# A change to a kernel

A Trainium2 kernel in raw Bass. Each change is traced through the code before it is run; then its result is given, and at the end why.

## The inputs

From the reference program:

~~~python
kernel_name = 'mk_perceiver_d2_seqx_r2_9aad09'
~~~

The reference program's inputs, by name, type and shape:

~~~text
x: float32 [16, 64, 512]
ctx_512: float32 [16, 1601, 256]
L0_xattn_Wq: float32 [512, 512]
L0_xattn_bq: float32 [512]
L0_xattn_Wk: float32 [256, 512]
L0_xattn_bk: float32 [512]
L0_xattn_Wv: float32 [256, 512]
L0_xattn_bv: float32 [512]
L0_xattn_Wo: float32 [512, 512]
L0_xattn_bo: float32 [512]
L0_attn_W_logA: float32 [16, 1, 32]
L0_attn_b_logA: float32 [16, 1]
L0_attn_W_XBC: float32 [16, 160, 32]
L0_attn_b_XBC: float32 [16, 160]
L0_attn_W_gate: float32 [16, 32, 32]
L0_attn_b_gate: float32 [16, 32]
L0_attn_W_out: float32 [512, 512]
L0_attn_b_out: float32 [512]
L0_ffn_router_w: float32 [16, 512]
L0_ffn_router_b: float32 [16]
L0_ffn_w1: float32 [2048, 512]
L0_ffn_b1: float32 [2048]
L0_ffn_w2: float32 [512, 2048]
L0_ffn_b2: float32 [512]
L1_xattn_Wq: float32 [512, 512]
L1_xattn_bq: float32 [512]
L1_xattn_Wk: float32 [256, 512]
L1_xattn_bk: float32 [512]
L1_xattn_Wv: float32 [256, 512]
L1_xattn_bv: float32 [512]
L1_attn_Wq: float32 [512, 64]
L1_attn_Wk: float32 [512, 64]
L1_attn_Wv: float32 [512, 512]
L1_ffn_w_gate: float32 [1536, 512]
L1_ffn_w_up: float32 [1536, 512]
L1_ffn_w_down: float32 [512, 1536]
~~~

## The kernel

This version passes the check below. Parts that the changes do not touch are left out, as marked.

~~~python
from contextlib import ExitStack
import numpy as np
import concourse.bass as bass
from concourse import mybir
F32 = mybir.dt.float32
BF16 = mybir.dt.bfloat16
I16 = mybir.dt.int16
U16 = mybir.dt.uint16
ALU = mybir.AluOpType
ACT = mybir.ActivationFunctionType
AX = mybir.AxisListType.X
P = 128
B, L, D = 16, 64, 512
TOK = B * L
NT = TOK // P
KD = D // P
NK, CD = 1601, 256
KC = CD // P
H, DH = 16, D // 16
# ... lines 20 to 24 left out
QW = 401
QUARTERS = [(0, QW)] + [(QW + (QW - 1) * c, QW - 1) for c in range(3)]
# ... lines 27 to 29 left out
NROW = 4
ROWS = P // NROW
# ... lines 32 to 39 left out
class Kit:
    def __init__(self, nc, d, out):
        self.nc, self.d, self.out = nc, d, out
        self.used = []
# ... lines 44 to 49 stand in the diff
        self.scratch = {n: nc.dram_tensor(f"parts_{n}", (P, 2, WCOLS), BF16, kind="Internal").ap()
                        for n in Dequant.MATRICES}
    def sb(self, ctx, name, shape, dt=F32):
        return ctx.enter_context(self.nc.sbuf_tensor(name, shape, dt))
    def ps(self, ctx, name, shape, dt=F32):
        return ctx.enter_context(self.nc.psum_tensor(name, shape, dt))
    def sem(self, ctx, name):
        self.used.append(self.nc.alloc_semaphore(name=name))
# ... lines 58 to 68 stand in the diff
            pe.matmul(bank[:, 0:2 * P], pattern[:, 0:P], pattern, start=True, stop=True)
    def clear_semaphores(self):
# ... lines 71 to 73 left out
class Norm:
    def __init__(self, k, ctx, name, x, ident, banks, xT, loaded=None, xhat=None, split=None, home=None):
        self.split = split
        self.x, self.ident, self.banks, self.xT = x, ident, banks, xT
        self.loaded = loaded
        if home is None:
            self.stats = k.sb(ctx, name + "_stats", [P, NT, 6]) if loaded else k.stats
# ... lines 81 to 99 left out
    def small_on_vector(self, dve):
        before = NT if self.loaded else 0
# ... lines 102 to 118 left out
        dve.tensor_scalar(u, u, -0.5, 1.5, ALU.mult, ALU.add).then_inc(self.s_var, 1)
# ... lines 120 to 129 left out
    def turn_on_tensor(self, pe, t, ready=None):
        pe.wait_ge(*(ready or (self.s_hat, t + 1)))
        if t >= len(self.banks):
            pe.wait_ge(self.s_xT, t - len(self.banks) + 1)
        for j in range(KD):
            last = pe.transpose(self.banks[t % len(self.banks)][:, j * P:(j + 1) * P],
                                self.xhat[:, t, j * P:(j + 1) * P], self.ident[:])
        last.then_inc(self.s_turned, 1)
    def on_scalar(self, nc, act):
        self.root_on_scalar(nc, act)
        for t in range(NT):
            self.turned_on_scalar(nc, act, t)
    def root_on_scalar(self, nc, act):
        act.wait_ge(self.s_var, 1)
        nc.scalar.activation(self.small[:, 1, :], self.small[:, 0, :], ACT.Sqrt).then_inc(self.s_root, 1)
    def turned_on_scalar(self, nc, act, t):
        act.wait_ge(self.s_turned, t + 1)
        for dst in (self.xT,) if self.split is None else (self.xT, self.split[0]):
# ... lines 148 to 155 stand in the diff
                              ALU.subtract).then_inc(self.s_low, 1)
class SharedNorm(Norm):
    HALF = NT // 2
# ... lines 159 to 166 left out
    def wait_turned(self, eng, tiles):
        eng.wait_ge(self.s_xT, sum(t < tiles for t in self.BY_SCALAR))
        eng.wait_ge(self.s_xT_dve, sum(t < tiles for t in self.BY_VECTOR))
    def turn_on_tensor(self, pe, t):
        if t < self.HALF:
            pe.wait_ge(self.s_hat, t + 1)
        else:
            pe.wait_ge(self.s_hat_act, t - self.HALF + 1)
        if t >= len(self.banks):
            self.wait_turned(pe, t - len(self.banks) + 1)
        for j in range(KD):
            last = pe.transpose(self.banks[t % len(self.banks)][:, j * P:(j + 1) * P],
                                self.xhat[:, t, j * P:(j + 1) * P], self.ident[:])
        last.then_inc(self.s_turned, 1)
    def on_scalar(self, nc, act):
        self.root_on_scalar(nc, act)
        act.wait_ge(self.s_shift, 1)
        for t in range(self.HALF, NT):
            nc.scalar.activation(self.xhat[:, t, :], self.x[:, t, :], ACT.Identity, bias=self.shift[:, t:t + 1],
                                 scale=self.rstd[:, t, :]).then_inc(self.s_hat_act, 1)
        for t in self.BY_SCALAR:
            act.wait_ge(self.s_turned, t + 1)
            nc.scalar.copy(self.xT[:, :, t * P:(t + 1) * P],
                           self.banks[t % len(self.banks)][:].rearrange("p (j n) -> p j n", j=KD)).then_inc(self.s_xT, 1)
# ... lines 191 to 199 left out
PROJ = []
# ... lines 201 to 246 left out
def cross0_batches(k, ident, tri, low, qT, wk, wv, bk, catT, bvT, wo):
    nc, d = k.nc, k.d
    with ExitStack() as ctx:
# ... lines 250 to 261 left out
        last = kT[:, 0].rearrange("p s m n -> p (s m n)").bitcast(F32)
# ... lines 263 to 284 left out
        picks = pT[:].rearrange("p u h t n -> p (u h t n)")[:, 0:H * P].rearrange("p (h n) -> p h n", h=H)
# ... lines 286 to 289 left out
        s_x = [k.sem(ctx, f"q0_x_in{n}") for n in range(2)]
# ... lines 291 to 297 left out
        s_kept = k.sem(ctx, "q0_picks_kept")
# ... lines 299 to 303 left out
        norm = Norm(k, ctx, "q0", x, ident, quarter[0:2], xT, lambda t: (s_x[t // 4], 16), xhat=x, home=norm_home)
# ... lines 305 to 333 left out
        ctxT = d["ctxT"].rearrange("b (j p) n -> p b j n", p=P)
# ... lines 335 to 342 left out
        def _(sp):
            def load_chunk(b, c, ready):
# ... lines 345 to 348 left out
                n0, n = QUARTERS[c]
# ... lines 350 to 496 left out
        def _(pe):
# ... lines 498 to 500 left out
            def project(n, b_next, g):
                kind, c, m = PROJ[n]
# ... lines 503 to 507 left out
                for i, (hl_w, src, j) in enumerate(steps):
                    if kind == "K":
                        w0 = WKW * m + ROWS * (-turned(c) % NROW)
                        n0, w = QW * c, QUARTERS[c][1]
# ... lines 512 to 517 left out
            def scores_of(b, p):
                par = b % 2
# ... lines 520 to 526 left out
                for i, (hq, hk) in enumerate(((0, 0), (1, 0), (0, 1))):
                    for c, (n0, w) in enumerate(QUARTERS):
                        for u in range(2):
                            a = 2 * (p % 2) + u
                            rows = slice(ROWS * ((a + turned(c)) % NROW), ROWS * ((a + turned(c)) % NROW) + ROWS)
# ... lines 532 to 565 left out
            def folded(b, g):
# ... lines 567 to 574 left out
                for n in range(4):
                    for r in range(2):
                        for h in range(2):
                            pair = (NPAIR * b + 2 * n + r) % NINV
                            rows = slice(L * r + DH * h, L * r + DH * h + DH)
# ... lines 580 to 622 left out
        def _(act):
            def project_hi(n, par, g):
                kind, c, m = PROJ[n]
                act.wait_ge(ring_full, g + 1)
                if kind == "K":
                    n0, w = QW * c, QUARTERS[c][1]
# ... lines 629 to 680 left out
        def _(dve):
# ... lines 682 to 685 left out
            def project_hi(n, par, g):
                kind, c, m = PROJ[n]
                dve.wait_ge(ring_full, g + 1)
                if kind == "K":
                    n0, w = QW * c, QUARTERS[c][1]
# ... lines 691 to 696 left out
            def project_lo(n, par, g):
                kind, c, m = PROJ[n]
                dve.wait_ge(hi_done, g + 1)
                if kind == "K":
                    n0, w = QW * c, QUARTERS[c][1]
# ... lines 702 to 746 left out
            for n, (m, c) in enumerate(qgroups):
# ... lines 748 to 750 left out
                rows = qT[:, 8 * c:8 * c + 8, :, m, :]
                part = qf[:, n % 2, :].rearrange("p (b q) -> p b q", q=L)
# ... lines 753 to 763 left out
            for b, plan in enumerate(PLANS):
                for p in range(len(plan)):
# ... lines 766 to 777 left out
                    for e, g, vector in ring_events(b, p):
# ... lines 779 to 787 left out
                        elif e[0] in ("tile", "bias"):
# ... lines 789 to 797 left out
                            for n, done in ((0, hi_done), (D // 2, ring_free)):
                                w = slice(n, n + D // 2)
                                dve.tensor_tensor(to[:, w], ring[g % RING][:, w], to_add[:, w], ALU.add).then_inc(done, 1)
# ... lines 801 to 811 left out
def state_space(k, ident, tri, x):
    nc, d = k.nc, k.d
    with ExitStack() as ctx:
        xT = k.sb(ctx, "m_xT", [P, KD, TOK])
# ... lines 816 to 823 left out
        bX = k.sb(ctx, "m_bX", [P, D])
# ... lines 825 to 831 stand in the diff
        xb = k.sb(ctx, "m_xb", [P, 2, D])
        gT = k.sb(ctx, "m_gT", [P, KD, TOK])
        la3 = k.sb(ctx, "m_la", [P, NT, 64 + H])
        la = k.sb(ctx, "m_la_sum", [P, NT, H])
        cum3 = k.sb(ctx, "m_cum3", [P, TOK], BF16)
        minus3 = k.sb(ctx, "m_minus3", [P, TOK], BF16)
        ident_b = k.sb(ctx, "m_ident_b", [P, P], BF16)
# ... lines 839 to 846 stand in the diff
        spare = xT[:].rearrange("p j n -> p (j n)")
# ... lines 848 to 851 left out
        s_fhi = k.sem(ctx, "m_fw_high")
# ... lines 853 to 859 stand in the diff
        s_pf = k.sem(ctx, "m_p_free")
        s_x = k.sem(ctx, "m_x_full")
# ... lines 862 to 869 left out
        s_cumT = k.sem(ctx, "m_cumT_done")
# ... lines 871 to 876 left out
        s_xo = k.sem(ctx, "m_xo")
        s_out = k.sem(ctx, "m_out")
        norm = Norm(k, ctx, "m", x, ident, banks[0:2], xT)
# ... lines 880 to 886 left out
                "p b (g n) -> p b g n", g=2)
# ... lines 888 to 893 stand in the diff
            for i in range(16):
# ... lines 895 to 898 left out
                pool.tensor_tensor(fw_parts[:, u, 0], fw[:, u], zero[:].broadcast_to([P, 1024]), ALU.add).then_inc(s_fhi, 1)
# ... lines 900 to 902 left out
        def _(sp):
# ... lines 904 to 909 left out
            for dst, n in ((bB, "L0_attn_bB"), (bC, "L0_attn_bC")):
# ... lines 911 to 921 stand in the diff
                if i < 8:
                    src = d["L0_ffn_w1"].rearrange("(j p) n -> p j n", p=P)[:, i // 2, 1024 * (i % 2):1024 * (i % 2) + 1024]
                    sp.dma_start(fw[:, i % 2], src).then_inc(s_fw[i % 2], 16)
# ... lines 925 to 930 stand in the diff
            for i in range(16):
                for h, done in ((0, s_fhi), (1, s_flo)):
                    sp.wait_ge(done, i + 1)
                    src = fw_parts[:, i % 2, h].rearrange("p (q n) -> p q n", q=2)
# ... lines 935 to 938 left out
                    sp.dma_start(to, src).then_inc(s_fout[i % 2], 16)
# ... lines 940 to 944 left out
        def _(pe):
            def inputs(t):
# ... lines 947 to 953 left out
                last.then_inc(s_x, 1)
# ... lines 955 to 967 left out
            for n, (w, g, c) in enumerate(steps):
# ... lines 969 to 978 left out
                if n == 2:
                    pe.wait_ge(s_la3, 3)
                    for t in range(NT):
                        last = pe.matmul(banks[4 + t // 4][part_rows, P * (t % 4):P * (t % 4) + P], la3[:, t, :], tri[:],
                                         start=True, stop=True)
                    last.then_inc(s_c, 1)
                if n >= GATE_FROM:
                    if n == GATE_FROM:
                        pe.wait_ge(s_cumT, 12)
# ... lines 988 to 994 stand in the diff
                t, g = units[n]
# ... lines 996 to 1005 left out
            for n, (t, g) in enumerate(units):
                tile = slice(t * P, (t + 1) * P)
# ... lines 1008 to 1017 stand in the diff
                    products(n - 2)
                for a in range(4):
                    half = NS * ((a + t // 4) % 2)
                    r = slice(half, half + NS)
                    last = pe.matmul(banks[2 + 2 * (n % 2) + a % 2][:, P * (a // 2):P * (a // 2) + P],
                                     bT[r, 2 * g + a // 2, tile],
                                     cT[r, 2 * g + a // 2, tile], start=True, stop=True)
# ... lines 1025 to 1060 left out
        def _(dve):
            norm.on_vector(dve)
            dve.wait_ge(s_w, 16 * 6)
            for t in range(NT):
# ... lines 1065 to 1067 left out
                dve.tensor_tensor(xb[:, t % 2, :].rearrange("p (b g n) -> p b g n", b=2, g=2), projected(t)[:, :, :, 0:P],
                                  bX[:].rearrange("p (b g n) -> p b g n", b=2, g=2), ALU.add).then_inc(s_xb, 1)
                dve.tensor_tensor(la[:, t, :].rearrange("p (b g n) -> p b g n", b=2, g=2), projected(t)[:, :, :, P:XA],
                                  bA[:].rearrange("p (b g n) -> p b g n", b=2, g=2), ALU.add).then_inc(s_la, 1)
            dve.wait_ge(s_la, NT)
            dve.wait_ge(s_zero, 1)
            for n in range(3):
                dve.tensor_copy(la3[:, :, 32 * n:32 * n + H], la[:]).then_inc(s_la3, 1)
            dve.tensor_copy(ident_b[:], ident[:]).then_inc(s_bar, 1)
            dve.tensor_scalar(barred[:], tri[:].unsqueeze(1).broadcast_to([P, 4, P]), -BARRED, BARRED,
                              ALU.mult, ALU.add).then_inc(s_bar, 1)
            dve.wait_ge(s_c, 1)
            for n in range(2):
                c, sums = slice(512 * n, 512 * n + 512), banks[4 + n][part_rows, :]
                mid, low_ = slice(32, 32 + H), slice(64, 64 + H)
                dve.tensor_copy(cum3[part_rows, c], sums).then_inc(s_cumT, 1)
                dve.wait_ge(s_cumT, 6 * n + 1)
                dve.tensor_tensor(rest[part_rows, c], sums, cum3[part_rows, c], ALU.subtract).then_inc(s_cumT, 1)
                dve.wait_ge(s_cumT, 6 * n + 2)
                dve.tensor_copy(middle[part_rows, c], rest[part_rows, c]).then_inc(s_cumT, 1)
                dve.tensor_copy(cum3[mid, c], rest[mid, c]).then_inc(s_cumT, 1)
                dve.wait_ge(s_cumT, 6 * n + 3)
                dve.tensor_tensor(cum3[low_, c], rest[low_, c], middle[low_, c], ALU.subtract).then_inc(s_cumT, 1)
                dve.wait_ge(s_cumT, 6 * n + 5)
                dve.tensor_scalar(minus3[part_rows, c], cum3[part_rows, c], -1.0, None, ALU.mult).then_inc(s_cumT, 1)
            dve.wait_ge(s_b, 16 * 5)
            for n in range(2 * KD):
# ... lines 1095 to 1100 stand in the diff
                dve.tensor_tensor(yg[:, g, t * P:(t + 1) * P], banks[6 + n % 2][:, 0:P],
                                  gT[:, g, t * P:(t + 1) * P], ALU.mult).then_inc(s_yg, 1)
            def mixed(n):
# ... lines 1104 to 1107 left out
                for r in range(2):
                    last = dve.tensor_tensor(mix[:, n % 2, r::2, :], dec[:, n % 2, r::2, :],
                                             banks[2 + 2 * (n % 2) + r][:, 0:2 * P].rearrange("p (a i) -> p a i", a=2),
                                             ALU.mult)
                last.then_inc(s_mix, 1)
            for n, (t, g) in enumerate(units):
# ... lines 1114 to 1121 stand in the diff
                dve.wait_ge(s_xo, NT)
                dve.wait_ge(s_o, t + 1)
                dve.tensor_tensor(x[:, t, :], x[:, t, :], banks[6 + t % 2][:], ALU.add).then_inc(s_out, 1)
# ... lines 1125 to 1130 left out
def block_ffn(k, ident, x, wqk, bqk):
    nc, d = k.nc, k.d
    with ExitStack() as ctx:
# ... lines 1134 to 1160 left out
        banks = [k.ps(ctx, f"f_bank{n}", [P, 512]) for n in range(8)]
# ... lines 1162 to 1178 left out
        s_xo = k.sem(ctx, "f_x_bias")
# ... lines 1180 to 1183 left out
        norm = Norm(k, ctx, "f", x, ident, banks[0:2], xT, xhat=xhat, split=(xs[:, 0], xs[:, 1]))
# ... lines 1185 to 1187 left out
        AHEAD = 4
# ... lines 1189 to 1222 left out
        def _(pe):
            def routed(t):
                pe.wait_ge(norm.s_xT, t + 1)
                for j in range(KD):
                    last = pe.matmul(banks[2 + 4 * (t // 4)][:, NB * (t % 4):NB * (t % 4) + NB], xT[:, j, t * P:(t + 1) * P], rw[:, j, :],
                                     start=(j == 0), stop=(j == KD - 1))
                if t % 4 == 3:
                    last.then_inc(s_r, 1)
# ... lines 1231 to 1239 stand in the diff
                if c == 0 and blk % 4 == 0:
                    pe.wait_ge(w1_in[blk // 4], 16)
                if blk == 0:
                    pe.wait_ge(norm.s_low, 4 * c + 4)
                if n in (4, 5):
                    pe.wait_ge(s_v[n - 4], 1)
                if n >= 6:
                    pe.wait_ge(s_masked, n - 5)
                for i, (hw, hx) in enumerate(TERMS):
                    for j in range(KD):
                        pe.matmul(hidden_banks[n % 6][:], w1[:, blk // 4, hw, j, blk % 4 * BW:blk % 4 * BW + BW],
                                  xs[:, hx, j, 512 * c:512 * c + 512], start=(i == 0 and j == 0), stop=False)
# ... lines 1252 to 1255 left out
            def turned_masks(c):
                pe.wait_ge(s_v[c], 12)
# ... lines 1258 to 1265 stand in the diff
            for n in range(AHEAD):
                masks(n)
            for n in range(AHEAD, len(groups)):
# ... lines 1269 to 1272 left out
                hidden(n)
# ... lines 1274 to 1283 left out
            def next_weights():
# ... lines 1285 to 1296 left out
                for j in range(KD):
                    last = pe.matmul(out_banks[KD][:, KC:KC + 1], wkb[:, j, CD:CD + 1].broadcast_to([P, P]), bq[:, j:j + 1],
# ... lines 1299 to 1306 left out
        def _(act):
            def high(n):
# ... lines 1309 to 1316 stand in the diff
            for n, (blk, c) in enumerate(groups):
                act.wait_ge(s_h, n + 1)
# ... lines 1319 to 1334 left out
            nc.scalar.copy(bqk[:], out_banks[KD][:, 0:KC + 1]).then_inc(s_nextc, 1)
# ... lines 1336 to 1342 stand in the diff
            def tiles(c):
                return slice(4 * c, 4 * c + 4)
            def wide(a):
                return a.unsqueeze(2).broadcast_to([P, 4, NB])
            def softmax(c):
                dve.wait_ge(s_r, c + 1)
                z, p, s = logit[:, tiles(c), :], prob[:, tiles(c), :], stat[:, :, tiles(c)]
                dve.tensor_tensor(z, banks[2 + 4 * c][:, 0:4 * NB].rearrange("p (t n) -> p t n", t=4),
                                  rb[:].unsqueeze(1).broadcast_to([P, 4, NB]), ALU.add).then_inc(s_v[c], 1)
# ... lines 1352 to 1356 left out
                dve.tensor_reduce(s[:, 1], p, AX, ALU.add).then_inc(s_v[c], 1)
# ... lines 1358 to 1370 left out
            def beaten(c):
                dve.wait_ge(s_v[c], 8)
                dve.tensor_reduce(rank[:, 0, tiles(c), :], beats[:, 1], AX, ALU.add).then_inc(s_v[c], 1)
            def beating(c):
                dve.wait_ge(s_v[c], 8)
                dve.tensor_reduce(rank[:, 1, tiles(c), :], beats[:, 1].rearrange("p t i j -> p t j i"), AX,
                                  ALU.add).then_inc(s_v[c], 1)
            def masked_of(c):
                dve.wait_ge(s_v[c], 10)
                dve.tensor_tensor(rank[:, 2, tiles(c), :], rank[:, 0, tiles(c), :], rank[:, 1, tiles(c), :],
# ... lines 1381 to 1383 left out
                dve.scalar_tensor_tensor(mask[:, tiles(c), :], rank[:, 2, tiles(c), :], float(NB - 1 - TOPK),
                                         order[:].broadcast_to([P, 4, NB]), ALU.add, ALU.is_lt).then_inc(s_v[c], 1)
            def turned_mask(c):
                dve.wait_ge(s_mtt, c + 1)
                dve.tensor_scalar(maskT[:, 512 * c:512 * c + 512], banks[c][0:NB, :], -1.0, OFF,
# ... lines 1389 to 1397 stand in the diff
            compared(1)
# ... lines 1399 to 1402 left out
            for n in range(len(groups)):
                if n == SECOND:
                    turned_mask(1)
                if n >= NB and n - NB < NT:
                    dve.tensor_tensor(x[:, n - NB, :], x[:, n - NB, :], b2[:], ALU.add).then_inc(s_xo, 1)
                for i in dq.fronts(n):
                    dq.front_on_vector(dve, i)
                for i in dq.turns(n):
                    dq.low_on_vector(dve, i)
            dve.wait_ge(s_xo, NT)
            for t in range(NT):
                for slot in range(len(groups) + 3 * t, len(groups) + 3 * t + 3):
                    for i in dq.fronts(slot):
                        dq.front_on_vector(dve, i)
                    for i in dq.turns(slot):
                        dq.low_on_vector(dve, i)
# ... lines 1419 to 1432 stand in the diff
def cross1_queries(k, ident, x, wqk, bqk, qk, cq, cT, cT_in, cn, cn_in):
    nc, d = k.nc, k.d
    with ExitStack() as ctx:
        xT = k.sb(ctx, "yq_xT", [P, KD, TOK])
        bv = k.sb(ctx, "yq_bv", [P, D])
        row = k.sb(ctx, "yq_row", [1, TOK])
        banks = [k.ps(ctx, f"yq_bank{n}", [P, 512]) for n in range(8)]
# ... lines 1440 to 1446 left out
        s_x = k.sem(ctx, "yq_x_done")
        norm = SharedNorm(k, ctx, "yq", x, ident, banks[0:2] + banks[4:8], xT)
        block = ctx.enter_context(nc.Block())
        kgroups = [(m, c) for c in range(2) for m in range(KC)]
        @block.sync
# ... lines 1452 to 1461 stand in the diff
        def _(pe):
            norm.on_tensor(pe)
            for n, (m, c) in enumerate(kgroups):
# ... lines 1465 to 1470 left out
                if n == KC:
# ... lines 1472 to 1484 left out
        def _(dve):
            def keyed_out(n):
                m, c = kgroups[n]
                dve.wait_ge(s_k, n + 1)
                dve.tensor_scalar(qk[:, 4 * c:4 * c + 4, m, :], keyed[n][:].rearrange("p (t q) -> p t q", q=P),
                                  bqk[:, m:m + 1], None, ALU.add).then_inc(s_qk, 1)
            def biased_out(c):
                dve.wait_ge(s_c, 1)
                dve.tensor_copy(row[:, 512 * c:512 * c + 512], biased[c][32 * c:32 * c + 1, :]).then_inc(s_row, 1)
            def value_bias(t):
                dve.tensor_tensor(x[:, t, :], x[:, t, :], bv[:], ALU.add).then_inc(s_x, 1)
# ... lines 1496 to 1508 left out
            dve.tensor_scalar(cq[:], banks[6][:, 0:NT], bqk[:, KC:KC + 1], None, ALU.add).then_inc(s_x, 1)
# ... lines 1510 to 1516 stand in the diff
        oT = k.sb(ctx, "y_oT", [P, KC * P])
        wv = k.sb(ctx, "y_wv", [P, KC, D])
# ... lines 1519 to 1521 left out
        tb = [k.ps(ctx, f"y_turn{n}", [P, 512]) for n in range(2)]
# ... lines 1523 to 1529 stand in the diff
        s_t = k.sem(ctx, "y_turn_full")
        s_tf = k.sem(ctx, "y_turn_free")
        s_pv = k.sem(ctx, "y_pv_full")
# ... lines 1533 to 1536 left out
        s_of = k.sem(ctx, "y_oT_done")
# ... lines 1538 to 1593 stand in the diff
                    last.then_inc(s_t, 1)
                def product(j):
                    pe.wait_ge(s_tf, 4 * (u - 1) + j + 1)
                    for i, (k0, kw) in enumerate(TGROUPS[j]):
                        for s in range(2):
                            last = pe.matmul(pv[L * s:L * s + L, 0:CD], pT[0:kw, j, P * i + L * s:P * i + L * s + L],
                                             cn[0:kw, other, s, 4 * j + i, :],
                                             start=(j == 0 and i == 0), stop=(j == NTG - 1))
                    return last
                if finish:
                    pe.wait_ge(s_o, u - 1)
                    for j in range(KC):
# ... lines 1606 to 1626 stand in the diff
                    product(1)
                    turn(3)
                    product(2)
                    product(3).then_inc(s_pv, 1)
            each_tile(pe, tile)
        @block.scalar
        def _(act):
            def tile(u, par, scores, products, finish):
# ... lines 1635 to 1638 left out
                if finish:
                    act.wait_ge(s_to, u - 1)
                    nc.scalar.copy(oT[:], pv[:, CD:CD + KC * P]).then_inc(s_of, 1)
# ... lines 1642 to 1644 left out
                if scores:
                    act.wait_ge(s_m, 3 * u + 3)
                    nc.scalar.activation(prob[:, par, :], score[:, 0:NK], ACT.Exp, bias=stat[:, par, 2:3],
                                         accum_out=stat[:, par, 3:4]).then_inc(s_e, 1)
# ... lines 1649 to 1653 left out
        def _(dve):
            def tile(u, par, scores, products, finish):
                if scores:
# ... lines 1657 to 1673 stand in the diff
                    dve.wait_ge(s_e, u)
                    dve.reciprocal(rinv[:], stat[:, other, 3:4]).then_inc(s_inv, 1)
                    dve.wait_ge(s_inv, u)
                    dve.wait_ge(s_pv, u)
# ... lines 1678 to 1680 left out
def self1(k, ident, low, x, wug, wd, w_in):
    nc, d = k.nc, k.d
    with ExitStack() as ctx:
        xT = k.sb(ctx, "s_xT", [P, KD, TOK])
# ... lines 1685 to 1692 left out
        banks = [k.ps(ctx, f"s_bank{n}", [P, 512]) for n in range(8)]
# ... lines 1694 to 1698 left out
        s_s = k.sem(ctx, "s_scores_full")
# ... lines 1700 to 1707 left out
        s_x = k.sem(ctx, "s_x_done")
        norm = SharedNorm(k, ctx, "sn", x, ident, banks[0:6], xT)
        HALF = NT // 2
# ... lines 1711 to 1799 left out
        def _(dve):
# ... lines 1801 to 1805 left out
            for c in range(2):
                part = slice(HALF * c, HALF * c + HALF)
# ... lines 1808 to 1830 left out
class Dequant:
# ... lines 1832 to 1835 left out
    def __init__(self, k, ctx, stage):
# ... lines 1837 to 1851 left out
        for n, name in enumerate(self.MATRICES):
            src = k.d[name].rearrange("(o p) c -> p o c", p=P)
# ... lines 1854 to 1868 left out
    def on_sync(self, sp, between, other_loads):
        def load(i):
            if i >= self.SLOTS:
                sp.wait_ge(self.s_lo, i - self.SLOTS + 1)
            sp.dma_start(self.w[:, i % self.SLOTS, :].rearrange("p (o c) -> p o c", o=4),
                         self.pieces[i][0]).then_inc(self.s_in[i % self.SLOTS], 16)
# ... lines 1875 to 1922 left out
    def low_on_vector(self, dve, i):
        dve.wait_ge(self.s_hi, i + 1)
        dve.tensor_tensor(self.parts[:, i % self.PARTS, 1, :], self.w[:, i % self.SLOTS, :],
                          self.parts[:, i % self.PARTS, 0, :], ALU.subtract).then_inc(self.s_lo, 1)
def quant_ffn(k, ident, x, wug, wd, s_w):
    nc, d = k.nc, k.d
    with ExitStack() as ctx:
# ... lines 1930 to 1946 left out
        banks = [k.ps(ctx, f"g_bank{n}", [P, 512]) for n in range(8)]
# ... lines 1948 to 1972 left out
        s_x = k.sem(ctx, "g_x_done")
        s_st = k.sem(ctx, "g_stored")
        norm = Norm(k, ctx, "g", x, ident, banks, None, xhat=xhat)
# ... lines 1976 to 1980 left out
        AHEAD = 1
# ... lines 1982 to 2037 left out
        def _(act):
# ... lines 2039 to 2050 left out
            def hidden(n):
                w, m, c = groups[n]
                act.wait_ge(s_ug, n + 1)
                nc.scalar.mul((up, gate)[w][:, m, 512 * c:512 * c + 512], banks[2 + n % NB_G][:],
                              unit[:, 0, 0:1]).then_inc(s_ugc, 1)
# ... lines 2056 to 2091 left out
        def _(dve):
# ... lines 2093 to 2107 left out
            for n, done in ((0, norm.s_hat), (1, s_hat2)):
                dve.wait_ge(done, NT // 2)
                part = slice(NT // 2 * n, NT // 2 * n + NT // 2)
# ... lines 2111 to 2224 left out
        k.stats = k.sb(ctx, "x_stats", [P, NT, 6])
# ... lines 2226 to 2265 left out
    ctx = i["ctx_512"]
# ... lines 2267 to 2310 left out
~~~

## The check

Each version is built for the chip and then run in the instruction-level simulator with its race detector on. The run must end, and the outputs must be finite and agree with the reference within bounds. A version can fail by a data race, a semaphore race, a deadlock, NaN or inf, wrong values, a read of memory that it has not written, or a refusal by the build. The simulator fills memory that was never written with NaN and refuses most reads of bytes that still belong to an earlier tile.

## Change 1, to the kernel above

~~~diff
--- before.py
+++ after.py
@@ -44,6 +44,7 @@
         self.stats = None
         self.x = None
         self.picks = nc.dram_tensor("head_picks", (P, H * P), BF16, kind="Internal").ap()
+        self.cums = nc.dram_tensor("decay_sums", (2, P, TOK), BF16, kind="Internal").ap()
         self.w1 = nc.dram_tensor("ffn_w1_parts", (4, P, 2, KD, 512), BF16, kind="Internal").ap()
         self.w2 = nc.dram_tensor("ffn_w2_parts", (P, 2, NB, D), BF16, kind="Internal").ap()
         self.queries = nc.dram_tensor("q_rows", (B, P // 4, 4 * 2 * KD * L), BF16, kind="Internal").ap()
@@ -58,11 +59,7 @@
         return self.used[-1]
     def tile_stats(self, dve, x, t, done):
         dve.wait_ge(*done)
-        if isinstance(t, int):
-            dve.bn_stats(self.stats[:, t, :], x[:, t, :])
-        else:
-            dve.bn_stats(self.stats[:, bass.ds(t, 1), :].rearrange("p a n -> p (a n)"),
-                         x[:, bass.ds(t, 1), :].rearrange("p a n -> p (a n)"))
+        dve.bn_stats(self.stats[:, t, :], x[:, t, :])
     def keep_busy(self, pe, ident, bank, count):
         pattern = ident[:].bitcast(BF16)
         for _ in range(count):
@@ -148,8 +145,8 @@
             last = nc.scalar.copy(dst[:, :, t * P:(t + 1) * P],
                                   self.banks[t % len(self.banks)][:].rearrange("p (j n) -> p j n", j=KD))
         last.then_inc(self.s_xT, 1)
-    def low_on_vector(self, dve):
-        for t in range(NT):
+    def low_on_vector(self, dve, tiles):
+        for t in tiles:
             c = slice(t * P, (t + 1) * P)
             dve.wait_ge(self.s_xT, t + 1)
             dve.tensor_tensor(self.split[1][:, :, c], self.xT[:, :, c], self.split[0][:, :, c],
@@ -825,7 +822,8 @@
         bA = k.sb(ctx, "m_bA", [P, H])
         bO = k.sb(ctx, "m_bO", [P, D])
         part_rows = slice(0, 64 + H)
-        sel3 = k.sb(ctx, "m_sel3", [P, H, P], BF16)
+        rise = k.sb(ctx, "m_rise", [P, KD, TOK], BF16)
+        fall = k.sb(ctx, "m_fall", [P, KD, TOK], BF16)
         bT = k.sb(ctx, "m_bT", [P, NPAIR, TOK])
         cT = k.sb(ctx, "m_cT", [P, NPAIR, TOK])
         xn = k.sb(ctx, "m_xn", [P, NT, D])
@@ -839,8 +837,7 @@
         barred = k.sb(ctx, "m_barred", [P, 4, P], BF16)
         rest = k.sb(ctx, "m_cum_rest", [P, TOK])
         middle = k.sb(ctx, "m_cum_middle", [P, TOK], BF16)
-        decay = k.sb(ctx, "m_decay", [P, 2, 2, 4, P])
-        dec = decay[:, 1]
+        dec = k.sb(ctx, "m_decay", [P, 2, 4, P])
         mix = k.sb(ctx, "m_mix", [P, 2, 4, P])
         two = [k.ps(ctx, f"m_banks{n}", [P, 1024]) for n in range(4)]
         banks = [two[n // 2][:, 512 * (n % 2):512 * (n % 2) + 512] for n in range(8)]
@@ -853,7 +850,9 @@
         s_flo = k.sem(ctx, "m_fw_low")
         s_fout = [k.sem(ctx, f"m_fw_out{n}") for n in range(2)]
         s_zero = k.sem(ctx, "m_zero")
-        s_sel3 = k.sem(ctx, "m_sel3_in")
+        s_ones = k.sem(ctx, "m_ones_set")
+        s_kept = k.sem(ctx, "m_cum_kept")
+        s_rows = k.sem(ctx, "m_cum_rows_in")
         s_w = k.sem(ctx, "m_w_in")
         s_b = k.sem(ctx, "m_b_in")
         s_p = k.sem(ctx, "m_p_full")
@@ -888,6 +887,8 @@
         @block.gpsimd
         def _(pool):
             pool.memset(la3[:], 0.0).then_inc(s_zero, 1)
+            pool.memset(rise[:], 1.0).then_inc(s_ones, 1)
+            pool.memset(fall[:], 1.0).then_inc(s_ones, 1)
             pool.memset(zero[:], 0.0).then_inc(s_zero, 1)
             pool.wait_ge(s_zero, 2)
             pool.wait_ge(s_gT, 2 * KD)
@@ -911,11 +912,19 @@
                 sp.dma_start(dst[:].rearrange("p c n -> p (c n)"), d[n]).then_inc(s_b, 16)
             sp.dma_start(bG[:], d["L0_attn_bG"]).then_inc(s_b, 16)
             sp.dma_start(bO[:], d["L0_attn_bO"].partition_broadcast(P)).then_inc(s_b, 16)
-            sp.dma_start(sel3[:].rearrange("p h n -> p (h n)"), k.picks).then_inc(s_sel3, 16)
             sp.dma_start(wO[:], d["L0_attn_W_out"].rearrange("(g p) n -> p g n", p=P)).then_inc(s_b, 16)
             sp.wait_ge(s_w, 16 * 6)
             sp.wait_ge(s_b, 16 * 5)
-            sp.wait_ge(s_sel3, 16)
+            def spread_sums():
+                sp.wait_ge(s_cumT, 12)
+                for n, rows in enumerate((cum3, minus3)):
+                    sp.dma_start(k.cums[n, part_rows], rows[part_rows, :]).then_inc(s_kept, 16)
+                sp.wait_ge(s_kept, 32)
+                sp.wait_ge(s_ones, 2)
+                for part in range(3):
+                    for n, (dst, row) in enumerate(((rise, part), (fall, 3 + part))):
+                        src = k.cums[n, 32 * part:32 * part + H].rearrange("(g a) n -> a g n", a=4)
+                        sp.dma_start(dst[row::32], src).then_inc(s_rows, 16)
             def load_part(i):
                 if i >= 2:
                     sp.wait_ge(s_flo, i - 1)
@@ -925,6 +934,7 @@
                 else:
                     src = d["L0_ffn_w2"].rearrange("(j p) n -> p j n", p=P)[:, 2 * (i - 8):2 * (i - 8) + 2, :]
                     sp.dma_start(fw[:, i % 2].rearrange("p (j n) -> p j n", j=2), src).then_inc(s_fw[i % 2], 16)
+            spread_sums()
             sp.wait_ge(s_gT, 2 * KD)
             load_part(0)
             load_part(1)
@@ -988,7 +998,7 @@
                     gate(n - GATE_FROM)
             pe.wait_ge(s_pf, 2 * len(steps))
             pe.wait_ge(s_gT, 2 * KD)
-            pe.wait_ge(s_sel3, 16)
+            pe.wait_ge(s_rows, 16 * 6)
             pe.wait_ge(s_cumT, 12)
             pe.wait_ge(s_bar, 2)
             def products(n):
@@ -1008,10 +1018,9 @@
                 if n >= 2:
                     pe.wait_ge(s_dec, n - 1)
                 pe.matmul(banks[n % 2][:], ident_b[:], barred[:].rearrange("p a i -> p (a i)"), start=True, stop=False)
-                pe.matmul(banks[n % 2][:], cum3[part_rows, tile],
-                          sel3[part_rows, 4 * g:4 * g + 4, :].rearrange("p a i -> p (a i)"), start=False, stop=False)
                 for a in range(4):
-                    last = pe.matmul(banks[n % 2][:, P * a:P * a + P], sel3[part_rows, 4 * g + a, :], minus3[part_rows, tile],
+                    r = slice(32 * a, 32 * a + 6)
+                    last = pe.matmul(banks[n % 2][:, P * a:P * a + P], rise[r, g, tile], fall[r, g, tile],
                                      start=False, stop=(a == 3))
                 last.then_inc(s_r, 1)
                 if n >= 2:
@@ -1095,6 +1104,7 @@
                 dve.wait_ge(s_g, n + 1)
                 dve.tensor_scalar(gT[:, n // 2, 512 * (n % 2):512 * (n % 2) + 512], banks[4 + n % 2],
                                   bG[:, n // 2:n // 2 + 1], None, ALU.add).then_inc(s_gT, 1)
+                dve.tensor_tensor(x[:, n, :], x[:, n, :], bO[:], ALU.add).then_inc(s_xo, 1)
             def gated(n):
                 t, g = units[n]
                 dve.wait_ge(s_y, n + 1)
@@ -1114,8 +1124,6 @@
                 if n >= 3:
                     gated(n - 3)
                 mixed(n)
-                if 4 <= n < 4 + NT:
-                    dve.tensor_tensor(x[:, n - 4, :], x[:, n - 4, :], bO[:], ALU.add).then_inc(s_xo, 1)
             for n in range(len(units) - 3, len(units)):
                 gated(n)
             for t in range(NT):
@@ -1231,9 +1239,8 @@
             norm.turn_on_tensor(pe, 0)
             norm.turn_on_tensor(pe, 1)
             pe.wait_ge(s_in, 80)
-            for t in range(NT):
-                if t + 2 < NT:
-                    norm.turn_on_tensor(pe, t + 2)
+            for t in range(NT // 2):
+                norm.turn_on_tensor(pe, t + 2)
                 routed(t)
             def hidden(n):
                 blk, c = groups[n]
@@ -1258,8 +1265,15 @@
                 for t in range(4):
                     last = pe.transpose(banks[c][0:NB, P * t:P * t + P], mask[:, 4 * c + t, :], ident[:])
                 last.then_inc(s_mtt, 1)
-            for n in range(AHEAD - 1):
-                hidden(n)
+            hidden(0)
+            norm.turn_on_tensor(pe, 6)
+            routed(4)
+            hidden(1)
+            norm.turn_on_tensor(pe, 7)
+            routed(5)
+            routed(6)
+            hidden(2)
+            routed(7)
             turned_masks(0)
             hidden(AHEAD - 1)
             pe.wait_ge(s_mtc, 1)
@@ -1309,8 +1323,9 @@
                 blk, c = groups[n]
                 act.wait_ge(s_masked, n + 1)
                 nc.scalar.copy(h[:, 0, blk, 512 * c:512 * c + 512], masked[:, n % MASKED, :]).then_inc(s_hhi, 1)
-            norm.on_scalar(nc, act)
             for c in range(2):
+                for t in range(6 * c, 2 * c + 6):
+                    norm.turned_on_scalar(nc, act, t)
                 act.wait_ge(s_v[c], 3)
                 nc.scalar.activation(prob[:, 4 * c:4 * c + 4, :], logit[:, 4 * c:4 * c + 4, :], ACT.Exp).then_inc(s_e, 1)
             act.wait_ge(s_in, 80)
@@ -1336,7 +1351,7 @@
         @block.vector
         def _(dve):
             norm.on_vector(dve)
-            norm.low_on_vector(dve)
+            norm.low_on_vector(dve, range(NT // 2))
             dve.wait_ge(s_in, 80)
             dve.wait_ge(s_low, 1)
             dve.tensor_reduce(order[:, 0, :], lower[:], AX, ALU.add).then_inc(s_order, 1)
@@ -1389,9 +1404,11 @@
                                   ALU.add, ALU.mult).then_inc(s_mtc, 1)
             softmax(0)
             compared(0)
+            norm.low_on_vector(dve, range(NT // 2, 6))
             below(0)
             beaten(0)
             beating(0)
+            norm.low_on_vector(dve, range(6, NT))
             masked_of(0)
             softmax(1)
             turned_mask(0)
@@ -1419,14 +1436,15 @@
                 dve.wait_ge(s_y, t + 1)
                 dve.tensor_tensor(x[:, t, :], x[:, t, :], out_banks[t][:], ALU.add).then_inc(s_out, 1)
                 k.tile_stats(dve, x, t, (s_out, t + 1))
+NCT = 3
 def cross1(k, ident, x, wqk, bqk):
     nc, d = k.nc, k.d
     with ExitStack() as ctx:
         qk = k.sb(ctx, "y_qk", [P, NT, KC, P])
         cq = k.sb(ctx, "y_cq", [P, NT])
-        cT = k.sb(ctx, "y_ctxT", [P, 2, 2, KC, NK])
+        cT = k.sb(ctx, "y_ctxT", [P, NCT, 2, KC, NK])
         cn = k.sb(ctx, "y_ctx", [P, 2, 2, len(KTILES), CD])
-        cT_in = [k.sem(ctx, f"y_ctxT_in{n}") for n in range(2)]
+        cT_in = [k.sem(ctx, f"y_ctxT_in{n}") for n in range(NCT)]
         cn_in = [k.sem(ctx, f"y_ctx_in{n}") for n in range(2)]
         cross1_queries(k, ident, x, wqk, bqk, qk, cq, cT, cT_in, cn, cn_in)
         cross1_batches(k, ident, x, qk, cq, cT, cT_in, cn, cn_in)
@@ -1452,10 +1470,10 @@
         def _(sp):
             ctxT = d["ctxT"].rearrange("b (j p) n -> p b j n", p=P)
             sp.dma_start(bv[:], d["L1_xattn_bv"].partition_broadcast(P)).then_inc(s_in, 16)
-            for u in range(2):
+            for u in range(NCT):
                 for s in range(2):
                     sp.dma_start(cT[:, u, s], ctxT[:, 2 * u + s]).then_inc(cT_in[u], 16)
-                for s in range(2):
+                for s in range(2 if u < 2 else 0):
                     sp.dma_start(cn[:, u, s].rearrange("p t c -> p (t c)"), d["ctx"][2 * u + s]).then_inc(cn_in[u], 16)
             sp.wait_ge(s_in, 16)
         @block.tensor
@@ -1510,7 +1528,6 @@
 def cross1_batches(k, ident, x, qk, cq, cT, cT_in, cn, cn_in):
     nc, d = k.nc, k.d
     with ExitStack() as ctx:
-        qs = k.sb(ctx, "y_qs", [P, 2, KC, P])
         prob = k.sb(ctx, "y_prob", [P, 2, NK])
         pT = k.sb(ctx, "y_pT", [P, NTG, 512])
         o = k.sb(ctx, "y_o", [P, CD])
@@ -1523,7 +1540,6 @@
         pv = k.ps(ctx, "y_pv", [P, 512])
         wb = k.ps(ctx, "y_wout", [P, 512])
         s_w = k.sem(ctx, "y_w_in")
-        qs_in = [k.sem(ctx, f"y_qs_in{n}") for n in range(2)]
         s_s = k.sem(ctx, "y_scores_done")
         s_m = k.sem(ctx, "y_stat_step")
         s_e = k.sem(ctx, "y_exp_done")
@@ -1538,56 +1554,42 @@
         s_x = k.sem(ctx, "y_x_done")
         block = ctx.enter_context(nc.Block())
         ctxT = d["ctxT"].rearrange("b (j p) n -> p b j n", p=P)
-        ctxN = d["ctx"].rearrange("b p n -> p b n")
         @block.sync
         def _(sp):
-            def load(u, par, ready):
-                sp.wait_ge(s_s, ready)
-                sp.dma_start(qs[:, par], qk[:, bass.ds(u, 1)].rearrange("p a j q -> p (a j) q")).then_inc(qs_in[par], 16)
-                for s in range(2):
-                    src = ctxT[:, bass.ds(2 * u + s, 1)].rearrange("p a j n -> p (a j) n")
-                    sp.dma_start(cT[:, par, s], src).then_inc(cT_in[par], 16)
-                sp.wait_ge(s_pv, ready)
-                for s in range(2):
-                    src = ctxN[:, bass.ds(2 * u + s, 1)].rearrange("p a n -> p (a n)")
-                    sp.dma_start(cn[:, par, s].rearrange("p t c -> p (t c)"), src).then_inc(cn_in[par], 16)
+            def load_turned(u):
+                sp.wait_ge(s_s, u - NCT + 1)
+                for h in range(2):
+                    sp.dma_start(cT[:, u % NCT, h], ctxT[:, 2 * u + h]).then_inc(cT_in[u % NCT], 16)
+            def load_rows(u):
+                sp.wait_ge(s_pv, u - 1)
+                for h in range(2):
+                    sp.dma_start(cn[:, u % 2, h].rearrange("p t c -> p (t c)"), d["ctx"][2 * u + h]).then_inc(cn_in[u % 2], 16)
             sp.dma_start(wv[:], d["L1_xattn_Wv"].rearrange("(j p) n -> p j n", p=P)).then_inc(s_w, 16)
-            with sp.Fori(0, (NT - 2) // 2) as i:
-                for a in range(2):
-                    load(2 * i + 2 + a, a, 2 * i + 1 + a)
+            for u in range(2, NT):
+                if u + 1 < NT:
+                    load_turned(u + 1)
+                load_rows(u)
             sp.wait_ge(s_w, 16)
         def each_tile(eng, do):
-            do(0, 0, True, False, False)
-            do(1, 1, True, True, False)
-            do(2, 0, True, True, True)
-            do(3, 1, True, True, True)
-            with eng.Fori(0, (NT - 4) // 2) as i:
-                for a in range(2):
-                    do(2 * i + 4 + a, a, True, True, True)
-            do(NT, NT % 2, False, True, True)
-            do(NT + 1, (NT + 1) % 2, False, False, True)
+            for u in range(NT + 2):
+                do(u, u % 2, u < NT, 1 <= u <= NT, u >= 2)
         @block.tensor
         def _(pe):
             def tile(u, par, scores, products, finish):
                 other = 1 - par
                 if scores:
-                    n_in = 32 * (u // 2 + 1) if isinstance(u, int) else 16 * (u + (1 if par else 2))
-                    n_q = None if isinstance(u, int) else 8 * (u - (1 if par else 0))
-                    queries = qk[:, u] if isinstance(u, int) else qs[:, par]
-                    if not isinstance(u, int):
-                        pe.wait_ge(qs_in[par], n_q)
-                    pe.wait_ge(cT_in[par], n_in)
+                    pe.wait_ge(cT_in[u % NCT], 32 * (u // NCT + 1))
                     if products:
                         pe.wait_ge(s_e, u)
                     for c, (n0, w) in enumerate(CHUNKS):
                         for s in range(2):
                             for j in range(KC):
                                 last = pe.matmul(score[L * s:L * s + L, 512 * c:512 * c + w],
-                                                 queries[:, j, L * s:L * s + L], cT[:, par, s, j, n0:n0 + w],
+                                                 qk[:, u, j, L * s:L * s + L], cT[:, u % NCT, s, j, n0:n0 + w],
                                                  start=(j == 0), stop=(j == KC - 1))
                     last.then_inc(s_s, 1)
                 def turn(j):
-                    if j >= 2 or not (isinstance(u, int) and u == 1):
+                    if j >= 2 or u > 1:
                         pe.wait_ge(s_tf, 4 * (u - 1) + j - 1)
                     for i, (k0, kw) in enumerate(TGROUPS[j]):
                         last = pe.transpose(tb[j % 2][0:kw, P * i:P * i + P], prob[:, other, k0:k0 + kw], ident[:])
@@ -1606,21 +1608,20 @@
                         last = pe.transpose(pv[:, CD + P * j:CD + P * j + P], o[:, P * j:P * j + P], ident[:])
                     last.then_inc(s_to, 1)
                 if products:
-                    n_in = 32 * ((u - 1) // 2 + 1) if isinstance(u, int) else 16 * (u + (1 if par else 0))
                     pe.wait_ge(s_e, u)
-                    pe.wait_ge(cn_in[other], n_in)
+                    pe.wait_ge(cn_in[other], 32 * ((u - 1) // 2 + 1))
                     turn(0)
                     turn(1)
                 if finish:
                     pe.wait_ge(s_w, 16)
                     pe.wait_ge(s_of, u - 1)
-                    if not (isinstance(u, int) and u == 2):
+                    if u > 2:
                         pe.wait_ge(s_x, u - 2)
                     for j in range(KC):
                         last = pe.matmul(wb[:], oT[:, P * j:P * j + P], wv[:, j, :], start=(j == 0), stop=(j == KC - 1))
                     last.then_inc(s_wo, 1)
                 if products:
-                    if not (isinstance(u, int) and u == 1):
+                    if u > 1:
                         pe.wait_ge(s_o, u - 1)
                     product(0)
                     turn(2)
@@ -1657,17 +1658,13 @@
                     dve.wait_ge(s_s, u + 1)
                     dve.tensor_reduce(stat[:, par, 0:1], score[:, 0:NK], AX, ALU.max).then_inc(s_m, 1)
                     dve.wait_ge(s_m, 3 * u + 1)
-                    share = cq[:, u:u + 1] if isinstance(u, int) else cq[:, bass.ds(u, 1)]
+                    share = cq[:, u:u + 1]
                     dve.tensor_tensor(stat[:, par, 1:2], stat[:, par, 0:1], share, ALU.add).then_inc(s_m, 1)
                     dve.wait_ge(s_m, 3 * u + 2)
                     dve.tensor_tensor(stat[:, par, 2:3], share, stat[:, par, 1:2], ALU.subtract).then_inc(s_m, 1)
                 if finish:
                     dve.wait_ge(s_wo, u - 1)
-                    if isinstance(u, int):
-                        xt = x[:, u - 2, :]
-                    else:
-                        xt = x[:, bass.ds(u - 2, 1), :].rearrange("p a n -> p (a n)")
-                    dve.tensor_tensor(xt, xt, wb[:], ALU.add).then_inc(s_x, 1)
+                    dve.tensor_tensor(x[:, u - 2, :], x[:, u - 2, :], wb[:], ALU.add).then_inc(s_x, 1)
                     k.tile_stats(dve, x, u - 2, (s_x, u - 1))
                 if products:
                     other = 1 - par
~~~

### Trace

1. Hunks in order.
- `Kit.__init__`: new DRAM scratch `k.cums` (2, 128, 1024) BF16. `tile_stats`: dynamic-index branch removed.
- `Norm.low_on_vector`: takes a list of tiles.
- `state_space` buffers: `sel3` out, `rise` and `fall` [P, 4, 1024] BF16 in; `decay` becomes `dec`, half the size. Semaphores `s_ones`, `s_kept`, `s_rows` replace `s_sel3`.
- Pool: two more memsets. SP: `spread_sums`. PE: waits `s_rows`, and the decay matmuls use 6-row operands. DVE: `x += bO` moves into the gate loop.
- `block_ffn` PE: turns, routing and hidden groups interleave. ACT: `norm.on_scalar(nc, act)` replaced by a loop of `turned_on_scalar`. DVE: `low_on_vector` split in three.
- `cross1`: `cT` has 3 slots, `qs` goes, loops are unrolled.

2. `tile_stats` with integers only: the unrolled `each_tile` passes `u - 2` as a Python int, and the printed FFN call passes `t` from `range(NT)`. The remaining branch covers these.

3. Decay operands. `dst[row::32]` names partitions row, row+32, row+64 and row+96, with dim 0 carrying the step. The source `"(g a) n -> a g n"` with a=4 puts head 4g+a at partition 32a+row, column block g. `rise` holds cum parts in rows 0–2 and ones in rows 3–5; `fall` holds ones in 0–2 and minus parts in 3–5. The product over 6 rows is cum[m] − cum[n], which is what the two former `sel3` products summed to. Every row read was first set by `pool.memset(rise[:], 1.0)` or its twin.

4. Order of that data. DVE adds six to `s_cumT` per half, 12 in all; SP waits 12, stores twice, then `sp.wait_ge(s_kept, 32)`, the full count of both stores. Next `s_ones` 2 orders the memsets before the six loads, and PE waits 16 * 6 on `s_rows`. The stored `part_rows` 0–79 of `cum3` are wholly written by the copy over `part_rows`, gap rows included, since `la3` was zeroed. DRAM and SBUF orders are closed by these waits.

5. Can `spread_sums` block? It precedes `sp.wait_ge(s_gT, 2 * KD)`. `s_cumT` needs `s_c`, from PE at n == 2, which needs the weights SP already loaded and `s_zero` 1 from Pool's first memset. No printed line on that path waits for `load_part`. It clears.

6. Row tiles. For a = 0..3 the new matmuls start at partitions 0, 32, 64 and 96 and all write `banks[n % 2]`, in neighbouring column ranges. The Trainium skill on PSUM says that TensorE writes from different row tiles into one bank and quadrant collide on the chip. The K=128 `ident_b` product comes first, but nothing separates the four that follow. The older score products choose half and bank together by `a % 2`, which avoids this. It is a true hardware hazard; whether the simulator models two TensorE streams overlapping is not shown. It stays open as a possible B.

7. `x[:, n, :] += bO` for n = 0..7: the loop is 2 * KD = 8 = NT trips, and `dve.wait_ge(s_b, 16 * 5)` covers `bO`. `s_xo` still reaches 8 before the final adds.

8. FFN PE order. Turns 0–5 with routing 0–3, then hidden(0), turn 6, routed 4, hidden(1), turn 7, routed 5 and 6, hidden(2), routed 7. Turn 6 waits `s_xT` 5; ACT turns 0–5 before its first Exp, so 5 is reached. Lows 4–5 on DVE need `s_xT` 6, also before that Exp; lows 6–7 need ACT tiles 6 and 7, which follow the Exp that waits `s_v[0]` 3, incremented before `compared(0)`. `turned_masks(0)` reuses bank 0 after routed 7 waited `s_xT` 8. Given finished xhat, the new order has no cycle in the printed lines.

9. But is xhat ever finished? The removed call was `norm.on_scalar(nc, act)`, whose body is `self.root_on_scalar(nc, act)` and then the eight turned tiles. The replacement calls only `norm.turned_on_scalar(nc, act, t)`: t = 0..5 for c = 0, 6 and 7 for c = 1. `root_on_scalar` is the one that does `act.wait_ge(self.s_var, 1)` and the Sqrt from `small[:, 0, :]` into `small[:, 1, :]` with `.then_inc(self.s_root, 1)`.

10. Could the root be issued elsewhere in this block? The ACT body runs from `def _(act):` through `high` straight into the changed lines, so none precedes the loop; the first ACT instruction is now `act.wait_ge(self.s_turned, 1)`. This norm is a plain `Norm`, and DVE still runs `norm.on_vector(dve)` unchanged. The lines of `on_vector` that consume the root are left out. However, `small[:, 1, :]` and `s_root` serve no purpose other than to hand the square root back to the vector engine for rstd, which the hat needs.

11. Following it: DVE reaches its wait for `s_root` ≥ 1 and holds. `s_hat` stays 0, so PE holds at `pe.wait_ge(*(ready or (self.s_hat, t + 1)))` in turn 0. `s_turned` stays 0, so ACT holds at tile 0 with nothing behind that can raise `s_root`. All three engines stop. Were the root not waited for, `small[:, 1, :]` would be read without having been written.

12. `cross1`. `load_turned(u)` for u = 3..7 waits `s_s` ≥ u − 2, when the scores of u − 3, the slot's last user, are done. PE waits 32 * (u // 3 + 1): 32 for u = 2, 64 for u = 3, 96 for u = 6. `load_rows(u)` waits `s_pv` u − 1, the product of u − 2. These counts agree. `cT` grows by 2*2*1601*4 = 25,616 bytes per partition, less 2,048 for `qs`; the total cannot be formed from the printed lines.

13. Weighing. The missing square root stops `block_ffn` on every schedule, provided DVE waits for it, which is what the semaphore is for. The row-tile sharing of a bank in step 6 is met earlier in the program, but depends on the simulator modelling that overlap. The forecast is a hang in the FFN's norm.

Verdict before the run: it deadlocks (chance of passing: 6 in 100).

### Result

The version failed with a data race.

~~~text
PsumBankConflict: PSUM bank conflict (core 0): PE WRITE(m_banks0) and the earlier PE WRITE(m_banks0) both use PSUM bank 0, partitions 0-31, and nothing orders them: the earlier instruction is PE instruction #9772 and engine PE is only synchronized with PE instructions through #9770. PSUM collision: two Tensor Engine matmuls from different row tiles (stationary operands at SBUF partitions 0 and 32, tiling mode 32x128) write the same PSUM bank quadrant (partitions 0-127 and 0-127) without ordering. The PE array runs different row tiles of one tiling mode concurrently; on trn2 this is NRT error 1004 (PSUM_COLLISION) at 4 or more fp32 columns per matmul and silently wrong sums at 1-2 columns.
Prior Instruction I-16903 :  PE Matmult out=[dt.float32@m_banks0_set:[[1024, 128], [1, 128]]] in=[dt.bfloat16@m_fall_set:[[4096, 6], [1, 128]], dt.bfloat16@m_rise_set:[[4096, 6], [1, 128]]] start_tensor_calc=False stop_tensor_calc=False tile_size=(32, 128) tile_position=(0, 0) 
Current Instruction I-16904 :  PE Matmult out=[dt.float32@m_banks0_set+128:[[1024, 128], [1, 128]]] in=[dt.bfloat16@m_fall_set+131072:[[4096, 6], [1, 128]], dt.bfloat16@m_rise_set+131072:[[4096, 6], [1, 128]]] start_tensor_calc=False stop_tensor_calc=False tile_size=(32, 128) tile_position=(32, 0) 
~~~

## Trying a fix

Step 6 found it: I-16903 and I-16904 are products a = 0 and 1, row tiles 0 and 32, both in bank 0 of `m_banks0`. A completion wait between products orders them without more banks. Steps 9 to 11 give a second fault: restore `root_on_scalar`.

~~~diff
--- before.py
+++ after.py
@@ -854,4 +854,5 @@
         s_kept = k.sem(ctx, "m_cum_kept")
         s_rows = k.sem(ctx, "m_cum_rows_in")
+        s_strip = k.sem(ctx, "m_decay_strip")
         s_w = k.sem(ctx, "m_w_in")
         s_b = k.sem(ctx, "m_b_in")
@@ -1021,6 +1022,10 @@
                 for a in range(4):
                     r = slice(32 * a, 32 * a + 6)
+                    if a > 0:
+                        pe.wait_ge(s_strip, 3 * n + a)
                     last = pe.matmul(banks[n % 2][:, P * a:P * a + P], rise[r, g, tile], fall[r, g, tile],
                                      start=False, stop=(a == 3))
+                    if a < 3:
+                        last.then_inc(s_strip, 1)
                 last.then_inc(s_r, 1)
                 if n >= 2:
@@ -1324,4 +1329,5 @@
                 act.wait_ge(s_masked, n + 1)
                 nc.scalar.copy(h[:, 0, blk, 512 * c:512 * c + 512], masked[:, n % MASKED, :]).then_inc(s_hhi, 1)
+            norm.root_on_scalar(nc, act)
             for c in range(2):
                 for t in range(6 * c, 2 * c + 6):
~~~

Each unit adds three to `s_strip`, and product a waits for 3 * n + a, exactly the increments of the products before it, so no two row tiles write the bank at once. The waits look only backwards on one queue and cannot deadlock. The root call restores what the old FFN call did first. Remaining risks are one more semaphore, left-out lines that conflict with the new FFN order, and faults in `cross1` not yet reached; passing is likelier than not. Chance of passing: 82 in 100.

The patched version passed the check.

The pass confirms that completion waits between the products remove the reported conflict; the patched version was not run on a chip. The patch cures the fault and keeps `rise` and `fall`, but gives up any overlap of the four row tiles. Another cure would lay every head's six rows at partitions 0 to 5, at a cost in SBUF. The root call was not tested alone, and that `on_vector` waits for it rests on left-out lines.

## Why change 1 failed

The rule comes from the message and from the Trainium skill's PSUM page: TensorE writes from different row tiles of one tiling mode must be ordered by software when they reach one bank and quadrant; disjoint columns do not help. Before the change, `sel3`, `cum3` and `minus3` were all read over `part_rows`, so these products shared one starting row. A chip would be harmed: the page measured error 1004 at such widths.

The trace in hindsight. Step 6 found the very pair and the rule, and then left it "as a possible B" because "whether the simulator models two TensorE streams overlapping is not shown". The check runs with the race detector on, the page says software must order different row tiles, and step 6 itself noted that nothing separates the four products. That was enough to make it the first forecast.

Step 13 then ranked the later `block_ffn` fault above it, while admitting that the row-tile sharing is "met earlier in the program".

The fault that steps 9 to 11 infer is separate: `norm.on_scalar(nc, act)` lost its `root_on_scalar`. The patched version puts that call back before the loop. The hang forecast from its absence was never run: the first run stopped at the bank conflict, and the lines of `on_vector` that would wait on `s_root` are left out.

To carry over. When a change makes matmuls read shorter row slices at different start partitions, check that products in different row tiles of one tiling mode write different PSUM banks or different quadrants of a bank, or are ordered by a completion wait or an explicit drain; disjoint columns within one bank and quadrant are not enough.
